# A change to a kernel

A Trainium2 kernel in Tile for eight cores. Each change is traced through the code before it is run; then its result is given, and at the end why.

## The inputs

From the reference program:

~~~python
kernel_name = 'mk_adaln_d1_jaxref_r8_442876'
~~~

The reference program's inputs, by name, type and shape, before any split over the cores:

~~~text
L0_attn_X: bfloat16 [4, 1024, 128]
L0_attn_Wq: bfloat16 [128, 128]
L0_attn_bq: bfloat16 [128]
L0_attn_Wk: bfloat16 [128, 128]
L0_attn_bk: bfloat16 [128]
L0_attn_Wv: bfloat16 [128, 128]
L0_attn_bv: bfloat16 [128]
L0_attn_Wo: bfloat16 [128, 128]
L0_attn_bo: bfloat16 [128]
L0_ffn_Wqkv: bfloat16 [6, 128, 3072]
L0_ffn_q_scale: bfloat16 [6, 64]
L0_ffn_k_scale: bfloat16 [6, 64]
L0_ffn_Wo: bfloat16 [6, 1024, 128]
L0_ffn_ln_g: bfloat16 [6, 128]
L0_ffn_ln_b: bfloat16 [6, 128]
L0_ffn_W1: bfloat16 [6, 128, 682]
L0_ffn_b1: bfloat16 [6, 682]
L0_ffn_W2: bfloat16 [6, 341, 128]
L0_ffn_b2: bfloat16 [6, 128]
L0_c: bfloat16 [4, 128]
L0_wmod: bfloat16 [128, 768]
~~~

## The kernel

This version passes the check below. Parts that the changes do not touch are left out, as marked.

~~~python
import numpy as np
import ml_dtypes
import concourse.bass as bass
from concourse import mybir
AF = mybir.ActivationFunctionType
ALU = mybir.AluOpType
bf = mybir.dt.bfloat16
f32 = mybir.dt.float32
T = 512
H = 34
W = H + T
NEG = -1e30
GROUPS = [list(range(8))]
LN_SET = "natural_log_exp_and_others"
def input_shard_spec():
    return {}
def _tables():
    half = np.arange(0, 64, 2, dtype=np.float64)
    inv = 1.0 / 10000.0 ** (half / 64)
    base = (half + 0.4 * 64) / (1.4 * 64)
    t = np.arange(-H, T, dtype=np.float64)
    ang = inv[:, None] * t[None, :]
    sc = base[:, None] ** ((t[None, :] - 239.0) / 16.0)
    tabs = np.stack([np.cos(ang) * sc, np.sin(ang) * sc, np.cos(ang) / sc, np.sin(ang) / sc])
    tabs = np.tile(tabs, (1, 4, 1)).transpose(1, 0, 2)
# ... lines 26 to 31 left out
    mask_h = np.tile(m, (1, 2))
# ... lines 33 to 41 left out
    hsel = np.stack([1.0 * ((r % 32 == s)[:, None] & ((r % 64 // 32)[:, None] == (r // 64)[None, :])) for s in range(2)], 1).reshape(128, 256)
# ... lines 43 to 61 left out
def kernel(tc, ins, outs):
    nc = tc.nc
    V, A, G, PE = nc.vector, nc.scalar, nc.gpsimd, nc.tensor
# ... lines 65 to 73 left out
    X = ins["L0_attn_X"].rearrange("b s d -> (b s) d")
# ... lines 75 to 79 left out
    ):
        def bigt(name):
            return big.tile([128, 2, 512], f32, name=name, tag="big")
        def smallt(name, shape=(128, 512), dt=f32):
            return small.tile(list(shape), dt, name=name, tag="small")
# ... lines 85 to 90 left out
        Xt = prep.tile([128, 8, 128], bf, name="Xt")
        cst = kp.tile([128, 128 + 96 + 66 + 32 + 128 + 96 + 128 + 32 + 256 + 512 + 256], bf, name="cst")
        wat = prep.tile([128, 4, 128], bf, name="wat")
        wmod = prep.tile([128, 768], bf, name="wmod")
        bv_row = prep.tile([1, 128], bf, name="bv_row")
        R = prep.tile([128, 128], bf, name="R")
        R2 = prep.tile([128, 128], bf, name="R2")
        c_b = prep.tile([128, 1], bf, name="c_b")
        ones32 = prep.tile([128, 32], bf, name="ones32")
        wpad = prep.tile([128, 2, 4, 4, 32], bf, name="wpad")
# ... lines 101 to 123 left out
        hsel = cst[:, 706:962].rearrange("p (s r) -> p s r", s=2)
# ... lines 125 to 127 left out
        def put(name, n):
            nonlocal o
            rows[name] = o
            o += n
            if n0 is None:
                return R[o - n : o, :]
            return R2[o - n - n0 : o - n0, :]
# ... lines 135 to 141 left out
        tabs = kp.tile([128, 4, W], bf, name="tabs")
        sp.dma_start(out=tabs[:], in_=tabs_d[:, :, :])
        flag = kp.tile([128, 1], f32, name="flag")
        gq.dma_start(out=flag[:], in_=flag_d[bass.ds(pid, 1), :].rearrange("o p -> p o"))
        wv_all = wp.tile([128, 6, 1024], bf, name="wv_all")
        wo_all = wp.tile([128, 6, 8, 128], bf, name="wo_all")
        w1_all = wp.tile([128, 6, 682], bf, name="w1_all")
        w2_all = wp.tile([128, 6, 3, 128], bf, name="w2_all")
        wqk = []
        def load_wqk(l):
            t_ = wp.tile([128, 2048], bf, name="wstage", bufs=1)
            sp.dma_start(out=t_[:], in_=ins["L0_ffn_Wqkv"][l, :, 0:2048])
            t2_ = wp.tile([128, 2, 4, 2, 4, 32], bf, name="wqk", bufs=3)
            for w in range(2):
                G.tensor_copy(
                    t2_[:, w].rearrange("d u a g e -> d u g a e"),
                    t_[:, 1024 * w : 1024 * w + 1024].rearrange("d (u g a e) -> d u g a e", u=4, g=4, a=2),
                )
            wqk.append(t2_)
# ... lines 161 to 182 left out
        eps = kp.tile([128, 1], f32, name="eps")
        V.memset(eps[:], 1e-5)
        st = prep.tile([128, 8, 6], f32, name="st")
        mv = prep.tile([128, 8, 2], f32, name="mv")
        rs = prep.tile([128, 8], f32, name="rs")
        xn = prep.tile([128, 8, 128], bf, name="xn")
        def token_norm(m):
            ks = slice(4 * m, 4 * m + 4)
            for k in range(4 * m, 4 * m + 4):
                V.bn_stats(st[:, k, :], Xt[:, k, :])
            for k in range(4 * m, 4 * m + 4):
                V.bn_aggr(mv[:, k, :], st[:, k, :])
            A.activation(rs[:, ks], mv[:, ks, 1], AF.Ln, bias=eps[:])
            A.activation(rs[:, ks], rs[:, ks], AF.Exp, scale=-0.5)
            for k in range(4 * m, 4 * m + 4):
                V.tensor_scalar(xn[:, k, :], Xt[:, k, :], mv[:, k, 0:1], rs[:, k : k + 1], op0=ALU.subtract, op1=ALU.mult)
        vec = kp.tile([128, nrows], f32, name="vec")
        def load_vec():
            ps = smallt("ps_vec1", (128, 128), bf)
            PE.transpose(ps[:], R2[:], ident)
            V.tensor_copy(vec[:, n0:nrows], ps[:, 0 : nrows - n0])
        def vcol(name, i=0, n=1):
            return vec[:, rows[name] + i : rows[name] + i + n]
        ones1 = kp.tile([1, 128], bf, name="ones1")
        V.memset(ones1[:], 1.0)
        nqs = kp.tile([128, 12], f32, name="nqs")
        def modulation(mp, c_col, wmod_, mod_):
            e_ = mp.tile([128, 1], f32, name="e_")
# ... lines 211 to 213 left out
            sf = mp.tile([128, 1], f32, name="sf")
            V.tensor_tensor(sf[:], c_col, e_[:], op=ALU.mult)
            sc_ = mp.tile([128, 3], bf, name="sc_")
# ... lines 217 to 226 left out
            sg = mp.tile([128, 2], f32, name="sg")
            ab_ = mp.tile([128, 2], f32, name="ab")
# ... lines 229 to 234 left out
        mod = kp.tile([128, 6], f32, name="mod")
        gabo = kp.tile([128, 1], f32, name="gabo")
        modulation(prep, c_b[:], wmod, mod)
        token_norm(0)
        ps = smallt("ps_vec0", (128, 128), bf)
# ... lines 240 to 243 left out
        X1 = kp.tile([128, T], f32, name="X1res")
        rng_f = kp.tile([128, 2, 6, 3], f32, name="rng_f")
        rng_a = kp.tile([128, 2, 3, 2], f32, name="rng_a")
        with tc.sbuf_pool(name="att", bufs=1) as ap, tc.sbuf_pool(name="attp", bufs=4) as app:
            hT = ap.tile([128, 1024], bf, name="hT")
            def hidden(m):
                ps = smallt("ps_hT", (128, 4, 128), bf)
                for k in range(4):
                    PE.transpose(ps[:, k, :], xn[:, 4 * m + k, :], ident)
                V.tensor_scalar(
                    hT[:, 512 * m : 512 * m + 512].rearrange("d (p t) -> d t p", t=4), ps[:], ca1, sa, op0=ALU.mult, op1=ALU.add
                )
            wvT = ap.tile([128, 128], bf, name="wvT")
            woT = ap.tile([128, 4, 128], bf, name="woT")
# ... lines 258 to 265 left out
            wopad = ap.tile([128, 4, 4, 32], bf, name="wopad")
            xTb = ap.tile([128, T], f32, name="xTb")
            QT = ap.tile([128, 4, 512], bf, name="QT")
            KT = ap.tile([128, 4, 1024], bf, name="KT")
            VA = ap.tile([128, 8, 16, 32], bf, name="VA")
# ... lines 271 to 273 left out
            oT = ap.tile([128, 4, 512], bf, name="oT")
            acc = {}
            pm = {}
            def proj_k(u, m):
                ps = smallt("ps_k")
                PE.matmul(ps[:], wpad[:, 1, u].rearrange("d g e -> d (g e)"), hT[:, 512 * m : 512 * m + 512], start=True, stop=True)
                if u == m == 0:
                    A.activation(KT[:, u, 512 * m : 512 * m + 512], ps[:], AF.Identity, bias=vcol("bk", u))
                else:
                    V.tensor_scalar(KT[:, u, 512 * m : 512 * m + 512], ps[:], vcol("bk", u), None, op0=ALU.add)
            def proj_q(u):
                ps = smallt("ps_q")
                PE.matmul(ps[:], wpad[:, 0, u].rearrange("d g e -> d (g e)"), hT[:, 0:512], start=True, stop=True)
                V.tensor_scalar(QT[:, u, :], ps[:], vcol("bq", u), None, op0=ALU.add)
            def proj_v(m):
                ps = smallt("ps_v", (128, 4, 128))
                for k in range(4):
                    kb = 4 * m + k
                    PE.matmul(ps[:, k, :], hT[:, 128 * kb : 128 * kb + 128], wvT[:], start=True, stop=False)
                    PE.matmul(ps[:, k, :], ones1[:], bv_row[:], start=False, stop=True)
                V.tensor_copy(VA[:, 4 * m : 4 * m + 4, :, 0:8], ps[:].rearrange("p k (h e) -> p k h e", h=16))
            def busy(ps, n, cols=512):
                for _ in range(n):
                    PE.matmul(ps, ident, cst[:, 0:cols], start=True, stop=True, skip_group_check=True)
            def scores(h, u, kp_):
                sc = [bigt("sca"), bigt("scb")]
                for kk in range(2):
                    kb = 2 * kp_ + kk
                    for g in range(4):
                        r0 = slice(32 * g, 32 * g + 8)
                        PE.matmul(
                            sc[g // 2][:, g % 2, 256 * kk : 256 * kk + 256],
                            KT[r0, u, 128 * kb : 128 * kb + 128], QT[r0, u, 256 * h : 256 * h + 256],
                            start=True, stop=True, tile_position=(32 * g, 0), skip_group_check=True,
                        )
                for i in range(2):
                    p_ = app.tile([128, 2, 512], bf, name="pm", bufs=6)
                    A.activation(p_[:], sc[i][:], AF.Exp, scale=1.0 / float(np.sqrt(8.0)))
                    pm[h, u, kp_, i] = p_
            def values(h, u, kp_):
                if kp_ == 0:
                    acc[h, u] = smallt("acc", (128, 2, 256))
                for kk in range(2):
                    kb = 2 * kp_ + kk
                    for what in range(2):
                        for g in range(4):
                            PE.matmul(
                                acc[h, u][32 * g : 32 * g + 32, what, :], ones32[:] if what else VA[:, kb, 4 * u + g, :],
                                pm[h, u, kp_, g // 2][:, g % 2, 256 * kk : 256 * kk + 256],
                                start=(kb == 0 and what == 0), stop=(kb == 7), tile_position=(0, 32 * g), skip_group_check=True,
                            )
            def finish(h, u):
                hs = slice(256 * h, 256 * h + 256)
                rec = s2.tile([128, 256], f32, name="rec", bufs=2)
                V.reciprocal(rec[:], acc[h, u][:, 1, :])
                V.tensor_tensor(oT[:, u, hs], acc[h, u][:, 0, :], rec[:], op=ALU.mult)
                return rec
            def extremes(h, u, rec):
                V.tensor_reduce(rng_a[:, h, u, 0:1], rec[:], op=ALU.max, axis=mybir.AxisListType.X)
                V.tensor_reduce(rng_a[:, h, u, 1:2], rec[:], op=ALU.min, axis=mybir.AxisListType.X)
            x = s2.tile([128, T], f32, name="x")
            xs = s2.tile([128, W], bf, name="xs")
            x1b = ap.tile([128, T], bf, name="x1b")
            xc = ap.tile([128, T], f32, name="xc")
            sq0 = ap.tile([128, T], bf, name="sq0")
            lv = ap.tile([128, T], f32, name="lv")
            tail = s2.tile([128, H], bf, name="tail")
            def out_a(h):
                hs = slice(256 * h, 256 * h + 256)
                ps = smallt("ps_x1", (128, 256))
                for u in range(4):
                    PE.matmul(ps[:], woT[:, u, :], oT[:, u, hs], start=(u == 0), stop=(u == 3))
                V.scalar_tensor_tensor(x1b[:, hs], ps[:], ga, xTb[:, hs], op0=ALU.mult, op1=ALU.add)
                V.scalar_tensor_tensor(X1[:, hs], ps[:], ga, xTb[:, hs], op0=ALU.mult, op1=ALU.add)
            def out_b(h):
                hs = slice(256 * h, 256 * h + 256)
                ps = smallt("ps_mean", (128, 256))
                PE.matmul(ps[:], mean_w, x1b[:, hs], start=True, stop=True)
                V.tensor_tensor(xc[:, hs], X1[:, hs], ps[:], op=ALU.subtract)
                if h == 0:
                    V.tensor_tensor(sq0[:, hs], xc[:, hs], xc[:, hs], op=ALU.mult)
                else:
                    A.activation(sq0[:, hs], xc[:, hs], AF.Square)
# ... lines 357 to 373 left out
            def tables(l):
                TC = TCs[l] = s2.tile([128, 2, 2, W], bf, name="TC")
                TS = TSs[l] = s2.tile([128, 2, 2, W], bf, name="TS")
                for w, nm in ((0, "qs"), (1, "ks")):
                    for ab in range(2):
                        G.tensor_scalar(TC[:, w, ab, :], tabs[:, 2 * w, :], vcol(f"{nm}{ab}", l), 1.0, op0=ALU.mult, op1=ALU.mult)
                    G.tensor_scalar(TS[:, w, 0, :], tabs[:, 2 * w + 1, :], nqs[:, 6 * w + l : 6 * w + l + 1], 1.0, op0=ALU.mult, op1=ALU.mult)
                    G.tensor_scalar(TS[:, w, 1, :], tabs[:, 2 * w + 1, :], vcol(f"{nm}0", l), 1.0, op0=ALU.mult, op1=ALU.mult)
            TCs, TSs = {}, {}
            every = [kp.tile([128, 8, H], bf, name=f"every{i}") for i in range(2)]
            def exchange(tail, l):
                ev = every[l % 2]
                with tc.collective(replica_groups=GROUPS, shared_outs=[ev[:]], sems=1) as cc:
                    cc.remote_dma_broadcast_einops(ev[:], tail[:], remote_sem=cc.sems[0], repeat="R p f -> S p R f")
                    cc.wait_inc(cc.sems[0], 16, acquire=[ev[:]])
                return ev
            vt = kp.tile([128, 8, 8, 64], bf, name="V0")
            vh = kp.tile([128, 8, 64], bf, name="VH0")
            flag64 = kp.tile([128, 64], bf, name="flag64")
            hsum_f = kp.tile([128, 32], bf, name="hsum_f")
            with tc.manual_schedule(engines={mybir.EngineType.PE, mybir.EngineType.Activation}):
# ... lines 395 to 401 left out
                for k, (h, u, k_) in enumerate(steps):
# ... lines 403 to 423 left out
                    if k == 11:
# ... lines 425 to 427 left out
                        lnb_b = kp.tile([128, 6], bf, name="lnb_b")
# ... lines 429 to 465 left out
        ):
            QZ = w1p.tile([128, 4, 2, 4, 33], bf, name="QZ")
            G.memset(QZ[:], 0.0)
            K = w1p.tile([128, 4, 2, T], bf, name="K")
            Q = w1p.tile([128, 4, 2, 32 + T], bf, name="Q")
            KH = w1p.tile([128, 4, 2, H], bf, name="KH")
            attnT = w1p.tile([128, 8, T], bf, name="attnT", tag="attnT")
            P, ropes = {}, {}
            def PEO():
                return tc.manual_schedule(engines={mybir.EngineType.PE})
            def ACTO():
                return tc.manual_schedule(engines={mybir.EngineType.Activation})
            def layer(l, x, xs, ev):
                def wview(w, u, ab):
                    return wqk[l][:, w, u, ab].rearrange("d g e -> d (g e)")
                TC, TS = TCs.pop(l), TSs.pop(l)
# ... lines 482 to 486 left out
                def dest(u, w):
                    return Q[:, u, :, 32 : 32 + T] if w == 0 else K[:, u, :, :]
                Es = {}
                def unit(u, w):
                    ps = bigt("ps_qk")
                    busy(ps[:, 0, :], 1)
                    for ab in range(2):
                        PE.matmul(ps[:, ab, :], wview(w, u, ab), xm, start=True, stop=True)
                    e = Es[u, w] = wk.tile([128, 2, 512], bf, name="E", bufs=6)
                    A.copy(e[:], ps[:])
                def square(u, w):
                    e = Es[u, w]
                    sq = sqs[u, w] = wk.tile([128, 2, 512], bf, name="sq", tag="sq", bufs=4)
                    if u in (1, 3):
                        A.activation(sq[:], e[:], AF.Square)
                    else:
                        (V if u == 0 else G).tensor_tensor(sq[:], e[:], e[:], op=ALU.mult)
                t2p = {}
                def rope_pool(u, w):
                    t2 = t2p[u, w] = wk.tile([128, 2, 512], bf, name="t2p", bufs=2)
                    for ab in range(2):
                        G.tensor_tensor(t2[:, ab, :], Es[u, w][:, 1 - ab, :], TS[:, w, ab, H:W], op=ALU.mult)
                def rope(u, w):
                    e = Es.pop((u, w))
                    t1 = wk.tile([128, 2, 512], bf, name="t1", tag="t1", bufs=2)
                    V.tensor_tensor(t1[:], e[:], TC[:, w, :, H:W], op=ALU.mult)
                    if u in (1, 3):
                        t2 = t2p.pop((u, w))
                    else:
                        t2 = wk.tile([128, 2, 512], bf, name="t2", bufs=2)
                        for ab in range(2):
                            V.tensor_tensor(t2[:, ab, :], e[:, 1 - ab, :], TS[:, w, ab, H:W], op=ALU.mult)
                    V.tensor_tensor(dest(u, w), t1[:], t2[:], op=ALU.add)
                def vproj(j, eng=None):
                    ps = smallt("ps_vj")
                    c0 = 1 if j < 0 else H + 64 * j
                    wv = wv_all[:, l].rearrange("d (a s f) -> d a s f", a=2, s=2)
                    for s in range(2):
                        PE.matmul(ps[64 * s : 64 * s + 64, :], xs[:, c0 : c0 + 64], wv[:, :, s, :], start=True, stop=True, tile_position=(0, 64 * s))
                    pv3 = ps[:].rearrange("p (h d) -> p h d", h=8)
                    if j < 0:
                        V.tensor_scalar(vh[:], pv3, flag[:], None, op0=ALU.mult)
                    else:
                        V.tensor_copy(vt[:, j], pv3) if eng is V else A.copy(vt[:, j], pv3)
                def norms(pp):
                    ssp = smallt("ssp")
                    for ab in range(2):
                        for w in range(2):
                            for s in range(2):
                                c0 = 32 * (2 * w + s)
                                PE.matmul(
                                    ssp[c0 : c0 + 32, :], sel, sqs[2 * pp + s, w][:, ab, :],
                                    start=(ab == 0), stop=(ab == 1), tile_position=(0, c0), skip_group_check=True,
                                )
                    return ssp
                def norms2(ssp):
                    mx = wk.tile([128, 512], f32, name="mx", bufs=1)
                    V.tensor_scalar(mx[:], ssp[:], 1e-24, None, op0=ALU.max)
                    A.activation(mx[:], mx[:], AF.Ln, scale=float(2.0**32))
                    nn = wk.tile([128, 512], bf, name="nn", bufs=2)
                    A.activation(nn[:], mx[:], AF.Exp, scale=-0.5)
                    return nn
                nbss = {}
                def spread(pp, nn, nbusy):
                    nbt = [bigt("nb0"), bigt("nb1")]
                    busy(nbt[0][:, 0, :], nbusy)
                    for s in range(2):
                        for w in range(2):
                            r0 = slice(64 * w + 32 * s, 64 * w + 32 * s + 32)
                            PE.matmul(nbt[s][:, w, :], selb[r0, :], nn[r0, :], start=True, stop=True, tile_position=(r0.start, 0))
                    for s in range(2):
                        nbs = nbss[pp, s] = wk.tile([128, 2, 512], bf, name="nbs", bufs=3)
                        A.mul(nbs[:], nbt[s][:], float(2.0**16))
                def scale(pp):
                    for s in range(2):
                        u = 2 * pp + s
                        nbs = nbss.pop((pp, s))
                        for w in range(2):
                            d_ = dest(u, w)
                            V.tensor_tensor(d_, d_, nbs[:, w : w + 1, :].to_broadcast([128, 2, 512]), op=ALU.mult)
                EH = wk.tile([128, 2, 4, 2, 33], bf, name="EH", bufs=1)
                def halo_unit():
                    psh = bigt("psh")
                    for w in range(2):
                        for u in range(4):
                            for ab in range(2):
                                PE.matmul(psh[:, w, 33 * (2 * u + ab) : 33 * (2 * u + ab) + 33], wview(w, u, ab), xs[:, 1:H], start=True, stop=True)
                    A.copy(EH[:].rearrange("p w u a f -> p w (u a f)"), psh[:, :, 0:264])
                    sqh = wk.tile([128, 2, 4, 2, 33], bf, name="sqh", bufs=1)
                    G.tensor_tensor(sqh[:], EH[:], EH[:], op=ALU.mult)
                    return sqh
                RH = wk.tile([128, 2, 4, 2, 33], bf, name="RH", bufs=1)
                def halo_rope():
                    t1h = wk.tile([128, 2, 4, 2, 33], bf, name="t1h", bufs=1)
# ... lines 581 to 592 left out
                def halo_norm(sqh):
# ... lines 594 to 603 left out
                    mxh = wk.tile([128, 2, 33], f32, name="mxh", bufs=1)
                    V.tensor_scalar(mxh[:], ssh[:], 1e-24, None, op0=ALU.max)
                    A.activation(mxh[:], mxh[:], AF.Ln, scale=float(2.0**32))
                    nnh = wk.tile([128, 2, 33], bf, name="nnh", bufs=1)
                    A.activation(nnh[:], mxh[:], AF.Exp, scale=-0.5)
                    return nnh
                def halo_scale(nnh):
                    nbh = smallt("nbh", (128, 2, 2, 2, 33))
                    nbhs = wk.tile([128, 2, 4, 33], bf, name="nbhs", bufs=1)
                    for w in range(2):
                        for s in range(2):
                            PE.matmul(nbh[:, s, w], selz[:, 2 * w + s, :], nnh[:], start=True, stop=True)
                    for s in range(2):
                        A.mul(nbhs[:, :, s:4:2, :], nbh[:, s], float(2.0**16))
                    G.tensor_tensor(Q[:, :, :, 31:32], RH[:, 0, :, :, 32:33], nbhs[:, 0, :, 32:33].unsqueeze(2).to_broadcast([128, 4, 2, 1]), op=ALU.mult)
                    G.tensor_tensor(KH[:, :, :, 0:33], RH[:, 1], nbhs[:, 1].unsqueeze(2).to_broadcast([128, 4, 2, 33]), op=ALU.mult)
                def scores(pp, i, nbusy, sc=None):
                    sc = sc or [bigt("sc0"), bigt("sc1")]
                    busy(sc[0][:, 0, :], nbusy)
                    for c in range(4):
                        for g in range(4):
                            r0 = slice(32 * g, 32 * g + 32)
                            PE.matmul(
                                sc[g // 2][32 * c : 32 * c + 32, g % 2, 0:384].rearrange("p (j q) -> p j q", j=4), ident[r0, r0],
                                (mask if c % 2 == g % 2 else mask_r)[r0, :].unsqueeze(1).to_broadcast([32, 4, 96]),
                                start=True, stop=False, tile_position=(32 * g, 32 * c), skip_group_check=True,
                            )
                    for jj in range(4):
                        j = 4 * i + jj
                        n = 96 if j < 7 else 64
                        for ab in range(2):
                            for s in range(2):
                                for g in range(4):
                                    r0 = slice(32 * g, 32 * g + 32)
                                    PE.matmul(
                                        sc[g // 2][64 * s : 64 * s + 64, g % 2, 96 * jj : 96 * jj + n],
                                        K[r0, 2 * pp + s, ab, 64 * j : 64 * j + 64],
                                        Q[r0, 2 * pp + s, ab, 32 + 64 * j : 32 + 64 * j + n],
                                        start=False, stop=True, tile_position=(32 * g, 64 * s), skip_group_check=True,
                                    )
                    for gp in range(2):
                        p = wk.tile([128, 2, 4, 96], bf, name="P", bufs=8)
                        A.activation(p[:].rearrange("p i j q -> p i (j q)"), sc[gp][:, :, 0:384], AF.Exp, scale=8.0)
                        P[pp, i, gp] = p
                def pblk(pp, g, j):
                    return P[pp, j // 4, g // 2][:, g % 2, j % 4, :]
                PH = wk.tile([128, 2, 4, 33], bf, name="PH", bufs=1)
                def halo_query(pp):
                    us_ = slice(2 * pp, 2 * pp + 2)
                    for g in range(4):
                        r0 = slice(32 * g, 32 * g + 32)
                        G.tensor_copy(QZ[r0, us_, :, g, :], Q[r0, us_, :, 31:64])
                def halo_scores():
                    sc = smallt("sch", (128, 2, 132))
                    for pp in range(2):
                        PE.matmul(
                            sc[:, pp, :].rearrange("p (i q) -> p i q", i=2), ident, mask_h[:, 0:66].unsqueeze(1).to_broadcast([128, 2, 66]),
                            start=(pp == 0), stop=False, skip_group_check=True,
                        )
                    for pp in range(2):
                        for ab in range(2):
                            for s in range(2):
                                u = 2 * pp + s
                                PE.matmul(
                                    sc[64 * s : 64 * s + 33, pp, :], KH[:, u, ab, 0:33], QZ[:, u, ab].rearrange("p g q -> p (g q)"),
                                    start=False, stop=True, tile_position=(0, 64 * s), skip_group_check=True,
                                )
                    A.activation(PH[:].rearrange("p a g q -> p (a g q)"), sc[:].rearrange("p a q -> p (a q)"), AF.Exp, scale=8.0)
                dns, pvs = {}, {}
                recd = wk.tile([128, 2, 512], bf, name="recd", bufs=1)
                ld = wk.tile([128, 512], f32, name="mx", bufs=1)
                def dens_mm(dn, lt, rh, g, c0, first):
                    PE.matmul(
                        dn[32 * g : 32 * g + 32, c0 : c0 + rh.shape[-1]], lt, rh,
                        start=first, stop=True, tile_position=(0, 32 * g), skip_group_check=True,
                    )
                def dens(pp, c0):
                    dn = dns[pp] = smallt("dn")
                    for j in range(8):
                        n = 96 if j < 7 else 64
                        q0 = c0 if j == 0 else 0
                        for g in range(4):
                            dens_mm(dn, hsum, pblk(pp, g, j)[:, q0:n], g, 64 * j + q0, j == 0)
                def dens_halo(pp, own):
                    if own:
                        dns[pp] = smallt("dnh", (128, 32))
                        for g in range(4):
                            dens_mm(dns[pp], hsum, pblk(pp, g, 0)[:, 0:32], g, 0, True)
                    for g in range(4):
                        dens_mm(dns[pp], hsum_f[:], PH[:, pp, g, 1:33], g, 0, False)
                def dens_inv(pp, c0, c1):
                    A.activation(ld[:, c0:c1], dns[pp][:, c0:c1], AF.Ln)
                    A.activation(recd[:, pp, c0:c1], ld[:, c0:c1], AF.Exp, scale=-1.0)
                def dens_range(pp, i, c0, c1):
                    dn = dns[pp]
                    V.tensor_reduce(rng_f[:, 0, l, i : i + 1], dn[:, c0:c1], op=ALU.max, axis=mybir.AxisListType.X)
                    V.tensor_reduce(rng_f[:, 1, l, i : i + 1], dn[:, c0:c1], op=ALU.min, axis=mybir.AxisListType.X)
                def values(pp, gg):
                    pv = pvs[pp, gg] = bigt("pv")
                    for j in range(-1, 8):
                        for e in range(2):
                            g = 2 * gg + e
                            for s in range(2):
                                if j < 0:
                                    continue
                                hs = slice(64 * s, 64 * s + 64)
                                n = 96 if j < 7 else 64
                                PE.matmul(
                                    pv[64 * e : 64 * e + 64, s, 64 * j : 64 * j + n], vt[hs, j, 4 * pp + g, :], pblk(pp, g, j)[hs, 0:n],
                                    start=(j == 0), stop=True, tile_position=(64 * s, 64 * e), skip_group_check=True,
                                )
                def values_halo(pp, gg):
                    for e in range(2):
                        g = 2 * gg + e
                        for s in range(2):
                            hs = slice(64 * s, 64 * s + 33)
                            PE.matmul(
                                pvs[pp, gg][64 * e : 64 * e + 64, s, 0:32], vh[hs, 4 * pp + g, :], PH[hs, pp, g, 1:33],
                                start=False, stop=True, tile_position=(64 * s, 64 * e), skip_group_check=True,
                            )
                nbv = {}
                def inv_spread(pp, gg, hf, eng=None):
                    nb = nbv[pp, gg, hf] = smallt("nbv", (128, 2, 256))
                    rs_ = slice(64 * gg, 64 * gg + 64)
                    for s in range(2):
                        PE.matmul(
                            nb[:, s, :], hsel[rs_, s, :], recd[rs_, pp, 256 * hf : 256 * hf + 256],
                            start=(s == 0), stop=True, tile_position=(64 * gg, 0), skip_group_check=True,
                        )
                    nbs_ = nbv[pp, gg, hf] = wk.tile([128, 2, 256], bf, name="nbvs", bufs=4)
                    (V.tensor_copy if eng is V else A.copy)(nbs_[:], nb[:])
                def normalise(pp, gg, hf):
                    hs = slice(256 * hf, 256 * hf + 256)
                    nb = nbv.pop((pp, gg, hf))
                    V.tensor_tensor(attnT[:, 4 * pp + gg : 4 * pp + gg + 3 : 2, hs], pvs[pp, gg][:, :, hs], nb[:], op=ALU.mult)
                x1 = s2.tile([128, T], f32, name="x1", bufs=1)
                x1b = s2.tile([128, 1 + T], bf, name="x1b", bufs=1)
                def query_m1():
                    nh = [smallt("nh0", (128, 8)), smallt("nh1", (128, 8))]
                    for k2 in (0, 4):
                        for pp in range(2):
                            for g in range(4):
                                for s in range(2):
                                    h0 = 64 * s
                                    col = 2 * pp + g // 2
                                    q0 = 64 * (g % 2)
                                    p1 = PH[h0 : h0 + 33, pp, g, 0:1]
                                    lt = vh[h0 : h0 + 33, 4 * pp + g, :] if k2 == 0 else flag64[h0 : h0 + 33, :]
                                    PE.matmul(nh[s][q0 : q0 + 64, k2 + col : k2 + col + 1], lt, p1, start=True, stop=True, tile_position=(h0, q0), skip_group_check=True)
                    rh = wk.tile([128, 2, 4], f32, name="rh", bufs=1)
                    aTh = wk.tile([128, 4, 2], bf, name="aTh", bufs=1)
                    for s in range(2):
                        V.tensor_scalar(rh[:, s, :], nh[s][:, 4:8], 1e-30, None, op0=ALU.max)
                    V.reciprocal(rh[:], rh[:])
                    for s in range(2):
                        V.tensor_tensor(aTh[:, :, s], nh[s][:, 0:4], rh[:, s, :], op=ALU.mult)
                    return aTh
                def wo_m1(aTh):
                    ps = smallt("ps_wh", (128, 1))
                    for c in range(8):
                        pp, s, gg = c // 4, (c // 2) % 2, c % 2
                        PE.matmul(ps[:], wo_all[:, l, c, :], aTh[:, 2 * pp + gg, s : s + 1], start=(c == 0), stop=(c == 7))
                    V.tensor_tensor(x1b[64:128, 0:1], ps[64:128, :], xs[64:128, H : H + 1], op=ALU.add)
                G.memset(x1b[0:64, 0:1], 0.0)
                wos = []
                def wo_first():
                    wos.append(bigt("ps_wo"))
                    for c in range(4):
                        PE.matmul(wos[0][:, 0, :], wo_all[:, l, c, :], attnT[:, c, :], start=(c == 0), stop=False, skip_group_check=True)
                def wo_half(hf):
                    c0, c1 = 256 * hf, 256 * hf + 256
                    ps = wos[0][:, 0, c0:c1]
                    for c in range(4, 8):
                        PE.matmul(ps, wo_all[:, l, c, :], attnT[:, c, c0:c1], start=False, stop=(c == 7), skip_group_check=True)
                    V.tensor_tensor(x1b[:, 1 + c0 : 1 + c1], ps, x[:, c0:c1], op=ALU.add)
                def wo_res(hf):
                    c0, c1 = 256 * hf, 256 * hf + 256
                    V.tensor_tensor(x1[:, c0:c1], wos[0][:, 0, c0:c1], x[:, c0:c1], op=ALU.add)
                xnew = s2.tile([128, T], f32, name="x")
                xsn = s2.tile([128, W], bf, name="xs") if l < 5 else None
                hn = wk.tile([128, T], bf, name="hn", tag="hn", bufs=1)
                lnsq = wk.tile([128, T], bf, name="lnsq", tag="lnsq", bufs=1)
                lnv = wk.tile([128, T], f32, name="lnv", tag="lnv", bufs=1)
                def ln(hf):
                    hs = slice(256 * hf, 256 * hf + 256)
                    ps = smallt("ps_xc", (128, 256))
                    PE.matmul(ps[:], cen_lo, x1b[:, 256 * hf + 1 : 256 * hf + 257], start=True, stop=False)
                    PE.matmul(ps[:], cen_hi, x1b[:, hs], start=False, stop=True)
                    A.activation(lnsq[:, hs], ps[:], AF.Square)
                    pv_ = bigt("ps_var")
                    busy(pv_[:, 0, :], 0)
                    PE.matmul(pv_[:, 0, 0:256], mean_w, lnsq[:, hs], start=True, stop=True)
                    A.activation(lnv[:, hs], pv_[:, 0, 0:256], AF.Ln, bias=eps[:])
                    A.activation(lnv[:, hs], lnv[:, hs], AF.Exp, scale=-0.5)
                    V.tensor_tensor(hn[:, hs], ps[:], lnv[:, hs], op=ALU.mult)
                def ff_up(hn):
                    us, pss = [], []
                    for c in range(3):
                        n = min(128, 341 - 128 * c)
                        ps = bigt("ps_f")
                        busy(ps[:, 0, :], 4 if c == 0 else 0)
                        for ag in (1, 0):
                            f0 = 341 * ag + 128 * c
                            PE.matmul(ps[0:n, ag, :], w1_all[:, l, f0 : f0 + n], hn[:], start=True, stop=True)
                        gl = wk.tile([128, T], bf, name="gl", bufs=3)
                        A.activation(gl[0:n, :], ps[0:n, 1, :], AF.Gelu, bias=vcol(f"b1g{c}", l)[0:n])
                        uu = wk.tile([128, T], bf, name="uu", bufs=3)
# ... lines 811 to 813 left out
                def ff_down(us):
# ... lines 815 to 819 left out
                    def put(dst, a, b):
                        V.scalar_tensor_tensor(dst, ps[:, a:b], b2, x1[:, a:b], op0=ALU.add, op1=ALU.add)
                    nxt = None
                    if l < 5:
                        tail = s2.tile([128, H], bf, name="tail")
# ... lines 825 to 827 left out
                    if l < 5:
                        A.copy(xsn[64:128, H + 1 : H + T], xnew[64:128, 0 : T - 1])
                        V.tensor_copy(xsn[0:64, H : H + T], xnew[0:64, :])
                    return nxt
                E_ = mybir.EngineType
                def warm(n):
                    if n:
                        busy(smallt("ps_warm")[:], n)
                with tc.manual_schedule(engines={E_.PE, E_.Activation, E_.DVE, E_.Pool}):
# ... lines 837 to 883 left out
                    dens(0, 32)
                    dens_inv(0, 32, 512)
                    vproj(6)
                    scale(1)
                    dens_range(0, 0, 32, 512)
                    halo_query(1)
                    if l < 5:
# ... lines 891 to 899 left out
                    dens_halo(0, True)
                    for gg in range(2):
                        inv_spread(0, gg, 1, V)
                    dens_inv(0, 0, 32)
                    dens_range(0, 2, 0, 32)
                    values(0, 0)
                    values_halo(0, 0)
                    normalise(0, 0, 1)
                    for gg in range(2):
                        inv_spread(0, gg, 0)
                    normalise(0, 0, 0)
                    values(0, 1)
                    values_halo(0, 1)
                    normalise(0, 1, 1)
                    normalise(0, 1, 0)
                    dens(1, 0)
                    dens_halo(1, False)
                    dens_inv(1, 0, 512)
                    values(1, 0)
                    values_halo(1, 0)
                    values(1, 1)
                    values_halo(1, 1)
                    dens_range(1, 1, 0, 512)
                    aTh = query_m1()
                    for gg in range(2):
                        inv_spread(1, gg, 0)
                    wo_first()
                    for gg in range(2):
                        normalise(1, gg, 0)
                    wo_m1(aTh)
                    for gg in range(2):
                        inv_spread(1, gg, 1)
                    for gg in range(2):
                        normalise(1, gg, 1)
                    wo_half(0)
                    wo_half(1)
                    ln(0)
                    ln(1)
# ... lines 938 to 947 left out
            fin = wk.tile([128, 514], bf, name="fin", tag="sq", bufs=4)
            lo_, hi_ = float(2.0**-96), float(2.0**96)
            lof, hif = float(2.0**-60), float(2.0**60)
            ok = wk.tile([128, 256], f32, name="ok", tag="t1", bufs=2)
# ... lines 952 to 954 left out
            okr = kp.tile([128, 2], f32, name="okr")
# ... lines 956 to 959 left out
            oka = kp.tile([128, 2, 3, 2], f32, name="oka")
# ... lines 961 to 965 left out
            y = wk.tile([128, T], bf, name="y", tag="sq", bufs=4)
# ... lines 967 to 972 left out
            allv = w1p.tile([128, 8, 514], bf, name="allv", tag="attnT")
# ... lines 974 to 981 left out
            bad_f = kp.tile([1, 1], f32, name="bad_f")
            V.tensor_reduce(bad_f[:], ps[:], op=ALU.max, axis=mybir.AxisListType.XY)
            bad_i = kp.tile([1, 1], mybir.dt.int32, name="bad_i")
# ... lines 985 to 987 left out
        def ln_cols(pool, src, n, out_f32):
            xb = pool.tile([128, n], bf, name="ln_xb")
# ... lines 990 to 993 left out
            sq_ = pool.tile([128, n], bf, name="ln_sq")
# ... lines 995 to 997 left out
            r_ = pool.tile([128, n], f32, name="ln_r")
# ... lines 999 to 1001 left out
        def softmax_rows(pool, s_, n, scale, h, width):
            m_ = pool.tile([128, 1], f32, name="m_")
            V.tensor_reduce(m_[:], s_, op=ALU.max, axis=mybir.AxisListType.XY if n > 1 else mybir.AxisListType.X)
            V.tensor_scalar(m_[:], m_[:], -scale, None, op0=ALU.mult)
            p_ = pool.tile([128, width], bf, name="p_")
            A.activation(p_[:].rearrange("q (n k) -> q n k", n=n) if n > 1 else p_[:], s_, AF.Exp, bias=m_[:], scale=scale)
            return p_
        def again():
            with tc.sbuf_pool(name="again", bufs=1) as r1, tc.sbuf_pool(name="again2", bufs=2) as r2:
                slow = r1.tile([128, 448], bf, name="slow")
                sp.dma_start(out=slow[:], in_=slow_d[:, :])
                same = slow[:, 320:448]
                wat_ = r1.tile([128, 4, 128], bf, name="wat_")
                for i, nm in enumerate(("Wq", "Wk", "Wv", "Wo")):
                    sp.dma_start(out=wat_[:, i, :], in_=ins["L0_attn_" + nm][:, :])
                wmod_ = r1.tile([128, 768], bf, name="wmod_")
                sp.dma_start(out=wmod_[:], in_=ins["L0_wmod"][:, :])
                bvr = r1.tile([1, 128], bf, name="bvr")
# ... lines 1020 to 1023 left out
                wT = r1.tile([128, 2, 128], bf, name="wT")
                V.tensor_copy(wT[:], ps[:, 2:4, :])
                wpad_ = r1.tile([128, 2, 4, 4, 32], bf, name="wpad_")
# ... lines 1027 to 1029 left out
                xcur = r1.tile([128, 33 + 1024], f32, name="xcur")
                V.memset(xcur[:, 0:33], 0.0)
                xmid = r1.tile([128, 1 + 1024], f32, name="xmid")
                V.memset(xmid[:, 0:1], 0.0)
                xnx = r1.tile([128, 1024], f32, name="xnx")
                xT = r1.tile([128, 1024], f32, name="xT")
                X1s = r1.tile([128, 1024], f32, name="X1s")
                hT_ = r1.tile([128, 1024], bf, name="hT_")
                QT_ = r1.tile([128, 4, 1024], bf, name="QT_")
                KT_ = r1.tile([128, 4, 1024], bf, name="KT_")
                VA_ = r1.tile([128, 8, 16, 10], bf, name="VA_")
                V.memset(VA_[:], 1.0)
                vb = r1.tile([128, 16, 66], bf, name="vb")
                V.memset(vb[:], 1.0)
                vl = r1.tile([32, 16, 66], bf, name="vl")
                V.memset(vl[:], 1.0)
                mod_ = r1.tile([128, 6], f32, name="mod_")
                Xt_ = r1.tile([128, 8, 128], bf, name="Xt_")
                wst = r1.tile([128, 2048], bf, name="wst")
                wg = r1.tile([128, 2, 4, 2, 4, 32], bf, name="wg")
                wv_ = r1.tile([128, 1024], bf, name="wv_")
                wo_ = r1.tile([128, 8, 128], bf, name="wo_")
                w1_ = r1.tile([128, 682], bf, name="w1_")
                w2_ = r1.tile([128, 3, 128], bf, name="w2_")
                tc_ = r1.tile([128, 2, 2, 160], bf, name="tc_")
                ts_ = r1.tile([128, 2, 2, 160], bf, name="ts_")
                Qb = r1.tile([128, 4, 2, 160], bf, name="Qb")
                Kb = r1.tile([128, 4, 2, 160], bf, name="Kb")
                ob = r1.tile([128, 16, 64], bf, name="ob")
                obT = r1.tile([128, 8, 128], bf, name="obT")
                oa = r1.tile([128, 16, 8], bf, name="oa")
                oaT = r1.tile([128, 128], bf, name="oaT")
                msk = r1.tile([128, 2, 8, 160], bf, name="msk")
# ... lines 1063 to 1065 left out
                lc = r1.tile([128, 13], f32, name="lc")
                c_b = r1.tile([128, 1], bf, name="c_b")
                c_f = r1.tile([128, 1], f32, name="c_f")
                with tc.For_i(0, 4, 1) as b:
# ... lines 1070 to 1077 left out
                    for m in range(2):
                        cs = slice(512 * m, 512 * m + 512)
                        xh = r2.tile([128, 512], f32, name="xh")
# ... lines 1081 to 1094 left out
                    with tc.For_i(0, 8, 1) as t:
                        qb = r2.tile([128, 4, 128], bf, name="qb")
                        V.tensor_copy(qb[:], QT_[:, :, bass.ds(t * 128, 128)])
                        for u in range(4):
                            for g in range(4):
# ... lines 1100 to 1110 left out
                                pT = r2.tile([128, 8, 128], bf, name="pT")
# ... lines 1112 to 1115 left out
                                rc = r2.tile([128, 1], f32, name="rc")
# ... lines 1117 to 1123 left out
                        o_ = r2.tile([128, 128], f32, name="o_")
                        V.tensor_scalar(o_[:], ps[:], vcol("bo"), mod_[:, 2:3], op0=ALU.add, op1=ALU.mult)
                        xq = r2.tile([128, 128], f32, name="xq")
# ... lines 1127 to 1129 left out
                    for m in range(2):
                        cs = slice(512 * m, 512 * m + 512)
                        xh = r2.tile([128, 512], f32, name="xh")
# ... lines 1133 to 1136 left out
                    with tc.For_i(0, 6, 1) as l:
# ... lines 1138 to 1162 left out
                        with tc.For_i(0, 8, 1) as t:
                            xb = r2.tile([128, 161], f32, name="xb")
                            V.tensor_copy(xb[:], xcur[:, bass.ds(t * 128, 161)])
                            mk = r2.tile([128, 160], bf, name="mk")
                            V.tensor_copy(mk[:], msk[:, 0, bass.ds(t, 1), :].rearrange("p o k -> p (o k)"))
                            xsb = r2.tile([128, 160], bf, name="xsb")
                            V.tensor_copy(xsb[0:64, :], xb[0:64, 1:161])
                            V.tensor_copy(xsb[64:128, :], xb[64:128, 0:160])
                            for u in range(4):
                                for w in range(2):
# ... lines 1173 to 1175 left out
                                    e_ = r2.tile([128, 2, 160], bf, name="eb")
                                    V.tensor_copy(e_[:], ps[:])
                                    sq_ = r2.tile([128, 2, 160], bf, name="sqb")
# ... lines 1179 to 1182 left out
                                    n_ = r2.tile([128, 160], f32, name="n_")
# ... lines 1184 to 1187 left out
                                    for ab in range(2):
                                        ta = r2.tile([128, 160], f32, name="ta")
                                        tb = r2.tile([128, 160], f32, name="tb")
# ... lines 1191 to 1202 left out
                            for u in range(4):
                                for g in range(4):
# ... lines 1205 to 1212 left out
                                    s_ = r2.tile([128, 160], f32, name="sl")
# ... lines 1214 to 1218 left out
                                    pT = r2.tile([128, 128], bf, name="pT0")
                                    V.tensor_copy(pT[:], pt[:, 0, :])
                                    pL = r2.tile([32, 128], bf, name="pT1")
# ... lines 1222 to 1225 left out
                                    rc = r2.tile([128, 1], f32, name="rc")
# ... lines 1227 to 1235 left out
                            x1_ = r2.tile([128, 128], f32, name="x1_")
                            V.tensor_tensor(x1_[:], ps[:], xb[:, 33:161], op=ALU.add)
                            V.tensor_copy(xmid[:, bass.ds(t * 128 + 1, 128)], x1_[:])
                            mb = r2.tile([128, 129], f32, name="mb")
                            V.tensor_copy(mb[:], xmid[:, bass.ds(t * 128, 129)])
                            xs_ = r2.tile([128, 128], f32, name="xs_")
                            V.tensor_copy(xs_[0:64, :], mb[0:64, 1:129])
                            V.tensor_copy(xs_[64:128, :], mb[64:128, 0:128])
                            hf = r2.tile([128, 128], f32, name="hf")
                            ln_cols(r2, xs_[:], 128, hf[:])
                            hb = r2.tile([128, 128], bf, name="hb")
                            V.tensor_copy(hb[:], hf[:])
                            us = []
                            for c in range(3):
# ... lines 1250 to 1254 left out
                                gl = r2.tile([128, 128], bf, name="glb")
                                ib, ia = ix[f"b1g{c}"], ix[f"b1a{c}"]
                                A.activation(gl[0:n, :], ps[0:n, 1, :], AF.Gelu, bias=lc[0:n, ib : ib + 1])
                                uu = r2.tile([128, 128], bf, name=f"uub{c}")
# ... lines 1259 to 1267 left out
                    yb = r1.tile([128, 1024], bf, name="yb")
                    V.scalar_tensor_tensor(yb[:], xnx[:], mod_[:, 5:6], X1s[:], op0=ALU.mult, op1=ALU.add)
                    yo = r1.tile([128, 8, 128], bf, name="yo")
# ... lines 1271 to 1281 left out
~~~

## The check

Each version is built for the chip and then run in the instruction-level simulator with its race detector on. The run must end, and the outputs must be finite and agree with the reference within bounds. A version can fail by a data race, a semaphore race, a deadlock, NaN or inf, wrong values, a read of memory that it has not written, or a refusal by the build. The simulator fills memory that was never written with NaN and refuses most reads of bytes that still belong to an earlier tile. Tile gives a tile its slot at its first write; tiles of one tag take their slots in the order in which the code first writes them, while other ready work may be reordered; a deadlock over slots is found when the kernel is built. The race detector takes semaphore waits and drains, with what follows from them, as order. Queue order serves between TensorE's matmuls and transposes, except in the row-tile case below; on another engine it does not order a compute instruction's write after an earlier compute instruction's read, whatever the distance. It also counts as data races, when nothing orders them, two engines on one PSUM bank and 32-partition quadrant, reads included; two matmuls from different row tiles of one tiling mode into one bank and quadrant; and two Pool instructions in which different Q7 cores both read or both write the same 16 partitions, the cores being counted from each operand's start partition. A wait on an engine's compute instruction covers its earlier compute instructions. Most reads of SBUF or PSUM bytes last written under another tensor's name are refused, padding included.

## Change 1, to the kernel above

~~~diff
--- before.py
+++ after.py
@@ -721,21 +721,20 @@
                                 pvs[pp, gg][64 * e : 64 * e + 64, s, 0:32], vh[hs, 4 * pp + g, :], PH[hs, pp, g, 1:33],
                                 start=False, stop=True, tile_position=(64 * s, 64 * e), skip_group_check=True,
                             )
-                nbv = {}
-                def inv_spread(pp, gg, hf, eng=None):
-                    nb = nbv[pp, gg, hf] = smallt("nbv", (128, 2, 256))
-                    rs_ = slice(64 * gg, 64 * gg + 64)
+                pvS, nbv = {}, {}
+                def values_out(pp, gg, eng):
+                    pvS[pp, gg] = wk.tile([128, 2, 512], bf, name="pvS", bufs=3)
+                    (V.tensor_copy if eng is V else A.copy)(pvS[pp, gg][:], pvs[pp, gg][:])
+                def inv_spread(pp):
+                    for gg in range(2):
+                        nbv[pp, gg] = bigt("nbv")
                     for s in range(2):
-                        PE.matmul(
-                            nb[:, s, :], hsel[rs_, s, :], recd[rs_, pp, 256 * hf : 256 * hf + 256],
-                            start=(s == 0), stop=True, tile_position=(64 * gg, 0), skip_group_check=True,
-                        )
-                    nbs_ = nbv[pp, gg, hf] = wk.tile([128, 2, 256], bf, name="nbvs", bufs=4)
-                    (V.tensor_copy if eng is V else A.copy)(nbs_[:], nb[:])
+                        for gg in range(2):
+                            rs_ = slice(64 * gg, 64 * gg + 64)
+                            PE.matmul(nbv[pp, gg][:, s, :], hsel[rs_, s, :], recd[rs_, pp, :], start=True, stop=True, tile_position=(64 * gg, 0))
                 def normalise(pp, gg, hf):
                     hs = slice(256 * hf, 256 * hf + 256)
-                    nb = nbv.pop((pp, gg, hf))
-                    V.tensor_tensor(attnT[:, 4 * pp + gg : 4 * pp + gg + 3 : 2, hs], pvs[pp, gg][:, :, hs], nb[:], op=ALU.mult)
+                    V.tensor_tensor(attnT[:, 4 * pp + gg : 4 * pp + gg + 3 : 2, hs], pvS[pp, gg][:, :, hs], nbv[pp, gg][:, :, hs], op=ALU.mult)
                 x1 = s2.tile([128, T], f32, name="x1", bufs=1)
                 x1b = s2.tile([128, 1 + T], bf, name="x1b", bufs=1)
                 def query_m1():
@@ -770,12 +769,14 @@
                     wos.append(bigt("ps_wo"))
                     for c in range(4):
                         PE.matmul(wos[0][:, 0, :], wo_all[:, l, c, :], attnT[:, c, :], start=(c == 0), stop=False, skip_group_check=True)
+                def wo_sum(hf):
+                    c0, c1 = 256 * hf, 256 * hf + 256
+                    V.tensor_tensor(x1b[:, 1 + c0 : 1 + c1], wos[0][:, 0, c0:c1], x[:, c0:c1], op=ALU.add)
                 def wo_half(hf):
                     c0, c1 = 256 * hf, 256 * hf + 256
                     ps = wos[0][:, 0, c0:c1]
                     for c in range(4, 8):
                         PE.matmul(ps, wo_all[:, l, c, :], attnT[:, c, c0:c1], start=False, stop=(c == 7), skip_group_check=True)
-                    V.tensor_tensor(x1b[:, 1 + c0 : 1 + c1], ps, x[:, c0:c1], op=ALU.add)
                 def wo_res(hf):
                     c0, c1 = 256 * hf, 256 * hf + 256
                     V.tensor_tensor(x1[:, c0:c1], wos[0][:, 0, c0:c1], x[:, c0:c1], op=ALU.add)
@@ -897,42 +898,41 @@
                     scores(1, 1, 0)
                     vproj(0, V)
                     vproj(-1)
+                    values(0, 0)
+                    values_halo(0, 0)
+                    values_out(0, 0, V)
                     dens_halo(0, True)
-                    for gg in range(2):
-                        inv_spread(0, gg, 1, V)
                     dens_inv(0, 0, 32)
                     dens_range(0, 2, 0, 32)
-                    values(0, 0)
-                    values_halo(0, 0)
-                    normalise(0, 0, 1)
-                    for gg in range(2):
-                        inv_spread(0, gg, 0)
-                    normalise(0, 0, 0)
+                    aTh = query_m1()
                     values(0, 1)
                     values_halo(0, 1)
-                    normalise(0, 1, 1)
-                    normalise(0, 1, 0)
+                    values_out(0, 1, A)
                     dens(1, 0)
                     dens_halo(1, False)
                     dens_inv(1, 0, 512)
+                    dens_range(1, 1, 0, 512)
+                    inv_spread(0)
+                    for hf in range(2):
+                        for gg in range(2):
+                            normalise(0, gg, hf)
                     values(1, 0)
                     values_halo(1, 0)
+                    values_out(1, 0, A)
                     values(1, 1)
                     values_halo(1, 1)
-                    dens_range(1, 1, 0, 512)
-                    aTh = query_m1()
-                    for gg in range(2):
-                        inv_spread(1, gg, 0)
+                    values_out(1, 1, A)
                     wo_first()
+                    inv_spread(1)
                     for gg in range(2):
                         normalise(1, gg, 0)
+                    wo_half(0)
                     wo_m1(aTh)
                     for gg in range(2):
-                        inv_spread(1, gg, 1)
-                    for gg in range(2):
                         normalise(1, gg, 1)
-                    wo_half(0)
+                    wo_sum(0)
                     wo_half(1)
+                    wo_sum(1)
                     ln(0)
                     ln(1)
                     wo_res(0)
~~~

### Trace

1. Hunks in order.
 - Hunk 1: adds `pvS` (tag "pvS", wk, bf16 [128,2,512], 3 slots) and `values_out`, which copies a `pv` PSUM tile to SBUF. `inv_spread(pp)` now fills two big tiles "nbv" per pp over 512 columns; the small "nbv" and SBUF "nbvs" go. `normalise` reads pvS (SBUF) and nbv (PSUM).
 - Hunk 2: the add into `x1b` moves out of `wo_half` into `wo_sum`.
 - Hunk 3: reorders the calls. `values(0,0)` precedes `dens_halo(0, True)`, `query_m1` moves up, `inv_spread(0)` follows `dens_inv(1,...)`, and `wo_half(0)` precedes `wo_m1`.

2. PSUM slot counts; the pool lines are left out. In the passing order `values(1,0)`, `values(1,1)` and `wo_first` hold three bigs at once, since the last readers of both pv tiles come after PE work behind `wo_first`. So big has at least 3 slots, or 6 banks. `query_m1` interleaves nh0 and nh1, so small has at least 2. Eight banks give exactly 3 big and 2 small.

3. Do the bigs deadlock? First writes, all on PE: sc0, sc1 (from `scores(1, 1, 0)`), pv00, pv01, nbv00, nbv01, pv10, pv11, ps_wo, nbv10, nbv11, ps_var, ps_var. Each takes the slot of the tile three earlier.
 - pv01 takes sc0's slot, freed by the scores Exp on Activation. nbv00 takes sc1's, likewise. nbv01 takes pv00's, freed by `values_out(0, 0, V)`.
 - pv10 takes pv01's, freed by `values_out(0, 1, A)`. pv11 takes nbv00's, freed by `normalise(0,0,1)`. ps_wo takes nbv01's, freed by `normalise(0,1,1)`.
 - nbv10 takes pv10's and nbv11 takes pv11's, both freed by Activation copies written above `inv_spread(1)`.
 - The first ps_var takes nbv10's, freed by `normalise(1,0,1)`; the second takes nbv11's, freed by `normalise(1,1,1)`. ps_wo stays until `wo_res(1)`, so three are live at most.
 Every releasing instruction stands earlier in its engine's order than anything that depends on the new tile.

4. Does a releaser wait on later PE work? `normalise(0,...)` on DVE needs `inv_spread(0)`. That needs recd[:, 0, :], written by `dens_inv(0, 32, 512)` and `dens_inv(0, 0, 32)`, both earlier on Activation. The `dens_range(1, 1, 0, 512)` in front on DVE needs dn of pp 1, which PE writes before `inv_spread(0)`. `values_out(0, 1, A)` precedes `dens_inv(1, 0, 512)`, and its matmuls precede `dens(1, 0)`. No cycle appears.

5. Smalls, two slots: vproj(0), vproj(-1), dnh, nh0, nh1, dn1, ps_wh, ps_xc, ps_xc.
 - dnh takes vproj(0)'s slot, freed by the DVE copy. nh0 takes vproj(-1)'s. nh1 takes dnh's: its readers `dens_inv(0, 0, 32)` and `dens_range(0, 2, 0, 32)` stand above `query_m1`.
 - dn1 takes nh0's, freed by query_m1's DVE ops; ps_wh takes nh1's. ps_xc takes dn1's, freed by `dens_inv(1,...)` and `dens_range(1,...)`; the second takes ps_wh's, freed by the add in `wo_m1`.
 This also runs without a cycle.

6. Does the early `query_m1` read unwritten data? It reads PH for both pp, vh and flag64. vh is written by `vproj(-1)`, above it. PH is one tile written whole by `halo_scores`, and the old `dens_halo(0, True)` at this place already read it. aTh is read later by `wo_m1`, with nothing reusing its slot between. Closed.

7. pvS: four tiles per layer, three slots. The fourth, pvS11, reuses pvS00's slot, last read by `normalise(0,0,1)`, which stands before `values_out(1, 1, A)`. All 512 columns of both s are copied after `values_halo`, which adds columns 0:32. The pv banks are full: j=0..6 cover 0:480 with overlap and j=7 writes 448:512.

8. Row tiles in `inv_spread`: gg=0 uses tile (0,0) and gg=1 tile (64,0). May they meet in one bank? Outputs are `nbv[pp, gg][:, s, :]`: each gg has its own big tile and each s its own 2 KiB bank (512 fp32). Four matmuls, four banks. An earlier pv in the same slot came from other row tiles, but its evacuating copy waited for it and the slot wait covers that copy.

9. Start flags: is any accumulated sum cleared? Each nbv bank gets one matmul with start and stop true, so first_mm clears no other group. In ps_wo bank 0, only c=0 of `wo_first` starts, covering 512 columns; c=1..3 and both halves add. The Trainium skill's PSUM page says a matmul without first_mm adds where the bit is set, which holds here.

10. Bank conflict on ps_wo: `wo_sum(0)` reads columns 0:256 while `wo_half(1)` writes 256:512 of the same bank. In code order `wo_sum(0)` comes first, and Tile's bank-overlap tracking makes the two engines' accesses to one tensor's bank follow that order. `wo_sum(1)` follows `wo_half(1)` in the same way. `dens_inv(1,...)` on Activation and `dens_range(1,...)` on DVE now stand side by side on dn1; the same tracking serialises them.

11. `normalise` operands: in0 is bf16 SBUF, in1 fp32 PSUM, out bf16 SBUF, all [128,2,256]. The PSUM page of the Trainium skill allows a VectorE instruction at most one PSUM tensor input; there is exactly one. The copies read two banks and write SBUF, legal on both engines.

12. attnT indices: pp=0 writes chunks 0,2 and 1,3 for both hf before `wo_first` reads 0..3. pp=1, hf=0 writes 4..7 before `wo_half(0)`; hf=1 before `wo_half(1)`. x1b: `wo_m1` writes column 0 of rows 64..127 and `wo_sum` columns 1..512, all before `ln(0)`, whose `cen_hi` matmul reads column 0.

13. Values: the old code multiplied fp32 pv by bf16 nbs; the new multiplies bf16 pv by the fp32 spread of an already bf16 recd. The spread selects one entry per row, so nothing was lost there before. The change adds one bf16 rounding of pv, about 2^-9 relative, with no range loss. The output attnT was bf16 already.

14. Space: pvS takes 3 × 2 KiB and nbvs freed 4 × 1 KiB, a growth of 2 KiB per partition. The total cannot be formed from the printed lines; growth is small.

15. Weighing: no race, cycle or unwritten read was found. The riskiest new access is nbv in the scarce bigs with ps_wo live; it closes through `values_out(1, 0, A)` and `values_out(1, 1, A)` standing above `inv_spread(1)`. What remains is the unseen SBUF total and the added rounding. The forecast is that the version will pass.

Verdict before the run: it passes the check (chance of passing: 80 in 100).

### Result

The version passed the check.

## Why change 1 passed

A near version deadlocked:

~~~text
concourse.bass_interp.DeadlockException: Deadlock detected!
Tile x1b_2602 (needed by I-2603, InstMemset from kernel.py::766) is waiting for a slot of tag 'x1b' (without tag= or offset=, a tile's tag is its name) of pool 'st2' (bufs=1); all of that tag's slots are held by x1b_1541.
Tile wstage_4156 (needed by I-4157, InstDMACopy from kernel.py::153) is waiting for a slot of tag 'wstage' (without tag= or offset=, a tile's tag is its name) of pool 'wts' (bufs=1); all of that tag's slots are held by wstage_3095.
Tile nh1_2471 (needed by I-2473, InstMatmult from kernel.py::751) is waiting for a slot of tag 'small' of pool 'small' (bufs=2); all of that tag's slots are held by dn_2324, nh0_2470.
[cut]
~~~

From that version to this one:

~~~diff
--- before.py
+++ after.py
@@ -904,4 +904,6 @@
                     dens_halo(0, True)
                     dens_inv(0, 0, 32)
+                    dens_range(0, 2, 0, 32)
+                    aTh = query_m1()
                     values(0, 1)
                     values_halo(0, 1)
@@ -910,6 +912,6 @@
                     dens_halo(1, False)
                     dens_inv(1, 0, 512)
+                    dens_range(1, 1, 0, 512)
                     inv_spread(0)
-                    dens_range(0, 2, 0, 32)
                     for hf in range(2):
                         for gg in range(2):
@@ -926,5 +928,4 @@
                         normalise(1, gg, 0)
                     wo_half(0)
-                    aTh = query_m1()
                     wo_m1(aTh)
                     for gg in range(2):
@@ -933,5 +934,4 @@
                     wo_half(1)
                     wo_sum(1)
-                    dens_range(1, 1, 0, 512)
                     ln(0)
                     ln(1)
~~~

The likeliest place to break was the "small" PSUM tag, which the near version's message gives as `bufs=2`. In the passing version the tiles run dnh, nh0, nh1, dn, ps_wh. nh1 takes dnh's slot, because `dens_range(0, 2, 0, 32)` stands above `aTh = query_m1()`. dn takes nh0's, and its last DVE reader, `dens_range(1, 1, 0, 512)`, stands before `inv_spread(0)` and depends on nothing later.

The near version had `query_m1()` after `wo_half(0)`, with dn still alive, and `dens_range(1, 1, 0, 512)` after `wo_sum(1)`. nh0 took dnh's slot and nh1 found the other held by dn: "all of that tag's slots are held by dn_2324, nh0_2470". DVE runs in manual order, so `dens_range` waited behind `wo_sum(1)`, which needs `wo_half(1)`, which stands on PE behind the nh1 matmuls. That is a cycle. The x1b and wstage lines are likely downstream, in later layers.

The deciding rule comes from the message and code: a slot is freed only after its tile's last access, here a read, and that access must not stand behind work that needs the slot. Change 1's old order also had `dens_range(1, 1, 0, 512)` just before `query_m1()`, which protected it. The diff moves three calls, and no run shows whether fewer of these moves would suffice.

On a chip. No chip run of this version is shown, and a pass in the simulator leaves that open.

The trace in hindsight. The forecast was right. Step 5 decided it: dn1's slot is "freed by `dens_inv(1,...)` and `dens_range(1,...)`", with dnh's readers above `query_m1`. Step 3 is false in "Each takes the slot of the tile three earlier": three before the first ps_var is ps_wo, still held until `wo_res(1)`, and three before the second is nbv10; its own last bullet gives nbv10 and nbv11 instead. Step 15 named nbv as the riskiest, while the near run broke on nh1 and dn. Step 2's "at least 2" smalls is confirmed by `bufs=2`. Step 6 rested on left-out lines for the `halo_scores` call and the writer of flag64. The pass settles the open doubts in step 15: the SBUF total fits and the added rounding stays within the check.

To carry over. When calls are reordered in a manual schedule with a two-slot PSUM tag, list the tag's tiles in first-write order and check that each old tile's last reader stands, on its own engine, ahead of everything that depends on the new tile.
